# A change to a kernel

A Trainium2 kernel in Tile. Each change is traced through the code before it is run; then its result is given, and at the end why.

## The inputs

The reference program's inputs, by name, type and shape:

~~~text
x: float32 [4, 56, 56, 256]
L0_conv_wq: float32 [256, 256]
L0_conv_bq: float32 [256]
L0_conv_wk: float32 [256, 256]
L0_conv_bk: float32 [256]
L0_conv_wv: float32 [256, 256]
L0_conv_bv: float32 [256]
L0_conv_wo: float32 [256, 256]
L0_conv_bo: float32 [256]
L1_conv_global_feat: float32 [8, 256]
L1_conv_pos: float32 [8, 1024, 3]
L1_conv_W_adj: float32 [256, 256]
L1_conv_W_aff: float32 [256, 256]
L1_conv_b_aff: float32 [256]
L1_conv_ln_gamma: float32 [256]
L1_conv_ln_beta: float32 [256]
L2_conv_w_qkv: float32 [256, 768]
L2_conv_b_qkv: float32 [768]
L2_conv_w_proj: float32 [256, 256]
L2_conv_b_proj: float32 [256]
L2_conv_rpb0: float32 [4, 13, 13]
L2_conv_rpb1: float32 [4, 13, 13]
L3_conv_qkv_weight: float32 [768, 256]
L3_conv_qkv_bias: float32 [768]
L3_conv_proj_weight: float32 [256, 256]
L3_conv_proj_bias: float32 [256]
L3_conv_rel_bias_table: float32 [169, 8]
L3_conv_rel_index: int32 [2401]
~~~

## The kernel

This version passes the check below. Parts that the changes do not touch are left out, as marked.

~~~python
from contextlib import ExitStack, contextmanager
import numpy as np
import concourse.bass as bass
import concourse.tile as tile
from concourse import mybir
from concourse._compat import with_exitstack
from concourse.masks import make_identity
FP = mybir.dt.float32
I32 = mybir.dt.int32
AF = mybir.ActivationFunctionType
ALU = mybir.AluOpType
AX = mybir.AxisListType
PSUM = bass.MemoryType.PSUM
NIMG = 4
S = 56
T = S * S
C = 256
P = 128
CC = C // P
HD = 32
NH = 8
SCALE = HD ** -0.5
NCH = 7
CH = T // NCH
QT = 112
NT = T // QT
PAD = S + 6
KP = 2 * PAD
G2 = S // 2
WN = 49
WC = 8 * WN
# ... lines 32 to 34 left out
NEG = -1e30
SUM_MAX = 1e15
TR, TC = 8, 14
NTC = S // TC
# ... lines 39 to 48 left out
QT2 = TR2 * TC
WC2 = TR2 * S
NSB = S // (2 * TR2)
# ... lines 52 to 83 left out
    ok = (dr >= 0) & (dr <= 6) & (dc >= 0) & (dc <= 6)
# ... lines 85 to 89 left out
    for a, b, i, j, r0, nr, c0, n, rows, first, at in types:
# ... lines 91 to 109 left out
    pr, pc = np.divmod(np.arange(QT), G2)
# ... lines 111 to 115 left out
    m3 = np.full((98, 4, 98), NEG, f)
# ... lines 117 to 130 left out
def fused_blocks(ctx: ExitStack, tc: tile.TileContext, d: dict, watch=None):
    nc = tc.nc
    out = d["out"]
    const = ctx.enter_context(tc.tile_pool(name="const", bufs=1))
    psum = None
    @contextmanager
    def psum_banks():
        nonlocal psum
        with tc.tile_pool(name="psum", bufs=2, space=PSUM, reuse_waits="tile") as psum:
            yield
        psum = None
    dram = ctx.enter_context(tc.tile_pool(name="dram", bufs=1, space=bass.MemoryType.DRAM))
    def ps_s():
        return psum.tile([P, 2, 512], FP, tag="s", name="ps_s")
    def ps_t():
        return psum.tile([P, 512], FP, tag="t", name="ps_t")
    def ps_m():
        return psum.tile([P, 512], FP, tag="m", name="ps_m")
    xT = const.tile([P, CC, T], FP, name="xT")
# ... lines 150 to 161 left out
    wqkv3, wp3 = weight("wqkv3", 3 * C), weight("wp3", C)
    vec = const.tile([P, 10, CC], FP, name="vec")
    nc.scalar.dma_start(out=vec, in_=d["vec"])
    bk0, bo0, bk2, bp2, bk3, bp3, adj = (vec[:, i, :] for i in range(7))
    qbias = const.tile([P, 3, CC], FP, name="qbias")
    nc.vector.tensor_scalar_mul(qbias, vec[:, 7:10, :], SCALE)
    bc = const.tile([P, 6, C], FP, name="bc")
    nc.scalar.dma_start(out=bc, in_=d["bc"].rearrange("(o n) c -> o n c", o=1).to_broadcast([P, 6, C]))
    bv0, bv2, bv3, baff, gamma, beta = (bc[:, i, :] for i in range(6))
    if not watch:
        real = const.tile([KP, 3], FP, name="real")
        nc.scalar.dma_start(out=real, in_=d["c_real"])
        bv0p = const.tile([KP, 3, C], FP, name="bv0p")
        for i in range(3):
            nc.vector.tensor_scalar_mul(bv0p[:, i, :], bv0[:KP], real[:, i:i + 1])
    ident = const.tile([P, P], FP, name="ident")
    make_identity(nc, ident)
    ndiag = const.tile([QT, QT], FP, name="ndiag")
    nc.vector.tensor_scalar_mul(ndiag, ident[:QT, :QT], NEG)
    ones = const.tile([P, P], FP, name="ones")
    nc.vector.memset(ones, 1.0)
    mhalf = const.tile([P, CC], FP, name="mhalf")
    nc.vector.memset(mhalf, -0.5)
    group = const.tile([P, P], FP, name="group")
    nc.scalar.dma_start(out=group, in_=d["c_group"])
    if not watch:
        m0 = const.tile([QT, 1, 8 * PAD], FP, name="m0")
        nc.scalar.dma_start(out=m0[:, 0, :], in_=d["c_m0"])
    if not watch:
        m1 = const.tile([QT, 4, 8, S], FP, name="m1")
        m1e = const.tile([QT, 4, 12, S], FP, name="m1e")
# ... lines 193 to 199 stand in the diff
            width = src.shape[2]
            flip = sp.tile([QT, QT], FP, tag=f"flip{n}", name="flip")
            nc.scalar.dma_start(out=flip, in_=d[f"c_flip{n}"])
            mk = sp.tile([QT, mask.shape[1]], FP, tag="mk", name="mk", bufs=2)
            nc.scalar.dma_start(out=mk, in_=mask)
            for h in range(4):
                hank = sp.tile([QT, nk, n], FP, tag="hank", name="hank", bufs=4)
                for qr in range(rows_q):
                    nc.sync.dma_start(
                        out=hank[qr * n:(qr + 1) * n],
                        in_=bass.AP(src.tensor, src[h, first - qr, 0].offset, [[1, n], [width, nk], [1, n]]))
                step = 512 // n
                for k in range(0, nk, step):
                    kk = min(step, nk - k)
                    pm = ps_m()
                    nc.tensor.matmul(pm[:QT, :kk * n], lhsT=flip, rhs=hank[:, k:k + kk, :],
                                     start=True, stop=True)
                    mv = mk.rearrange("p (k c) -> p k c", c=n)
                    mv = mv.to_broadcast([QT, kk, n]) if mv.shape[1] == 1 else mv[:, k:k + kk, :]
                    nc.vector.tensor_tensor(dst[:, h, k:k + kk, :],
                                            pm[:QT, :kk * n].rearrange("p (k c) -> p k c", c=n), mv, ALU.add)
        if not watch:
# ... lines 222 to 227 left out
        idx = sp.tile([P, WN * WN], I32, name="idx")
        nc.scalar.dma_start(out=idx, in_=d["relidx"].to_broadcast([P, WN * WN]))
        idxf = sp.tile([P, WN, WN], FP, name="idxf")
        nc.vector.tensor_copy(idxf.rearrange("p a b -> p (a b)"), idx)
        row = sp.tile([P, 2], I32, name="row")
        nc.gpsimd.iota(row, pattern=[[P, 2]], base=0, channel_multiplier=1)
        rowf = sp.tile([P, 2], FP, name="rowf")
        nc.vector.tensor_copy(rowf, row)
        hot = sp.tile([P, 2, WN, 98], FP, name="hot")
        tab = sp.tile([P, 2, NH], FP, name="tab")
        nc.scalar.dma_start(out=tab[:, 0], in_=d["table"][:P])
        nc.scalar.dma_start(out=tab[:NR - P, 1], in_=d["table"][P:])
# ... lines 240 to 246 stand in the diff
            for a, n in ((0, P), (1, NR - P)):
                nc.tensor.matmul(pb[:98, k * NH:(k + 1) * NH], lhsT=hot[:n, a, k, :], rhs=tab[:n, a, :],
                                 start=(a == 0), stop=(a == 1))
        base = sp.tile([98, NH, WN], FP, name="base")
# ... lines 251 to 261 stand in the diff
        gst = pool.tile([P, CC, 2], FP, name="gn_gst")
        dv = pool.tile([P, CC], FP, name="gn_dv")
        for h in range(CC):
            for c in range(NCH):
                nc.vector.bn_stats(out=st[:, h, c, :], in_=xT[:, h, c * CH:(c + 1) * CH])
            nc.vector.bn_aggr(out=mv[:, h, :], in_=st[:, h].rearrange("p a b -> p (a b)"))
        pm = ps_m()
        nc.tensor.matmul(pm[:, :CC], lhsT=group, rhs=mv[:, :, 0], start=True, stop=True)
        nc.vector.tensor_copy(gst[:, :, 0], pm[:, :CC])
        nc.vector.tensor_tensor(dv, mv[:, :, 0], gst[:, :, 0], ALU.subtract)
        nc.vector.tensor_tensor(dv, dv, dv, ALU.mult)
        nc.vector.tensor_tensor(dv, dv, mv[:, :, 1], ALU.add)
        pv = ps_m()
        nc.tensor.matmul(pv[:, :CC], lhsT=group, rhs=dv, start=True, stop=True)
# ... lines 276 to 282 stand in the diff
    def project(w, col, rhs, n):
        pm = ps_m()
        for h in range(CC):
            nc.tensor.matmul(pm[:, :n], lhsT=w[:, h, col:col + P], rhs=rhs(h),
                             start=(h == 0), stop=(h == CC - 1))
        return pm[:, :n]
    def evac(i, dst, src):
        if i % 2:
            nc.vector.tensor_copy(dst, src)
        else:
            nc.scalar.copy(dst, src)
    def attend(pool, width, head, units, po, sums):
        q, k, mask, v = units
        nk = mask.shape[2]
        s = ps_s()
        for j in range(2):
            nc.tensor.matmul(s[:QT, j, :nk], lhsT=q(head + j), rhs=k(head + j), start=True, stop=True)
        lg = pool.tile([QT, 2, width], FP, tag="lg", name="lg", bufs=3)
        lv = lg[:, :, :nk]
        nc.vector.tensor_tensor(lv, s[:QT, :, :nk], mask, ALU.add)
        nm = pool.tile([QT, 2], FP, tag="nm", name="nm", bufs=4)
        nc.vector.tensor_reduce(nm, lv, AX.X, ALU.max, negate=True)
        for j in range(2):
            nc.scalar.activation(lv[:, j], lv[:, j], AF.Exp, bias=nm[:, j:j + 1], scale=1.0,
                                 accum_out=sums[:, head + j:head + j + 1])
# ... lines 308 to 321 left out
    def finish_tile(pool, po, sums, n, store):
        rs = pool.tile([P, NH], FP, tag="rs", name="rs", bufs=2)
# ... lines 324 to 333 left out
    def out_project(w, bias, attn, g, half=None):
# ... lines 335 to 340 left out
    def layer0():
        with tc.tile_pool(name="l0", bufs=1) as big, tc.tile_pool(name="l0w", bufs=2) as pool, psum_banks():
            gst = group_stats(big)
            kT = big.tile([P, CC, PAD, PAD], FP, name="kT0")
# ... lines 345 to 351 left out
                xn = pool.tile([P, CC, 8, PAD], FP, tag="xn", name="xn0")
# ... lines 353 to 372 left out
            for g in range(NCH):
                xn = pool.tile([P, CC, 8 * PAD], FP, tag="xn", name="xnq0")
                qT = pool.tile([P, CC, CH], FP, tag="q", name="q0")
                attn = pool.tile([P, CC, CH], FP, tag="attn", name="attn0")
# ... lines 377 to 395 left out
    def attend_quads(pool, units):
        def logits(w):
            nk, nq, nu = w["nk"], w["nq"], len(w["pieces"])
            w["first"]()
            w["e"] = []
            s = [psum.tile([P, 2, 512], FP, tag=f"s{a}", name="ps_sq", bufs=1) for a in range(2)]
            for u, (k, q, *_) in enumerate(w["pieces"]):
                for j in range(4):
                    nc.tensor.matmul(s[j // 2][:nk, j % 2, u * nq:(u + 1) * nq], lhsT=k(j), rhs=q(j),
                                     start=True, stop=True)
            for a in range(2):
                e = pool.tile([P, 2, w["width"]], FP, tag=f"e{a}", name=f"e{a}", bufs=2)
                ev, sv = e[:nk, :, :nu * nq], s[a][:nk, :, :nu * nq]
                if a == 0:
                    nc.vector.tensor_tensor(ev, sv, w["mask"].to_broadcast([nk, 2, nu * nq]), ALU.add)
                    nc.scalar.activation(ev, ev, AF.Exp)
                else:
                    nc.scalar.activation(ev, sv, AF.Exp)
                    nc.gpsimd.tensor_tensor(ev, ev, w["emask"].to_broadcast([nk, 2, nu * nq]), ALU.mult)
                w["e"].append(e)
        def products(w):
            nk, nq = w["nk"], w["nq"]
            for k in range(2):
                for u, (_, _, v, start, stop) in enumerate(w["pieces"]):
                    po = w["o"](k, u)
                    for j in range(4):
                        nc.tensor.matmul(
                            po[j * HD:(j + 1) * HD], lhsT=ones[:nk, :HD] if k else v(j),
                            rhs=w["e"][j // 2][:nk, j % 2, u * nq:(u + 1) * nq], start=start, stop=stop)
            w["done"]()
        held = None
        for w in units:
            logits(w)
            w["fill"]()
            if held:
                products(held)
            held = w
        products(held)
    def spread(units, steps):
        n = len(units)
        for i, w in enumerate(units):
            mine = steps[i * len(steps) // n:(i + 1) * len(steps) // n]
# ... lines 438 to 443 stand in the diff
        with tc.tile_pool(name="l0", bufs=1) as big, tc.tile_pool(name="l0w", bufs=2) as pool, psum_banks():
            gst = group_stats(big)
            m0t = big.tile([P, 2, width], FP, name="m0t")
            for a in range(2):
                nc.sync.dma_start(out=m0t[:, a, :], in_=d["c_m0t"][a])
            outside = big.tile([P, 9, QT], FP, name="outside")
            nc.sync.dma_start(out=outside, in_=d["c_outside"].rearrange("(o n) q -> o n q", o=1).to_broadcast([P, 9, QT]))
            kE = big.tile([P, CC, 2, S, 17], FP, name="kE0")
            kI = big.tile([P, CC, 2, S, 20], FP, name="kI0")
            vd = dram.tile([T, C], FP, name="vd0")
            q, attns = {}, {}
            def project_rows(g):
                xn = pool.tile([P, CC, CH], FP, tag="xn", name="xn0")
                for h in range(CC):
                    normalise(xn[:, h, :], xT[:, h, g * CH:(g + 1) * CH], gst, h)
                qT = q[g] = pool.tile([P, CC, CH], FP, tag="q", name="q0", bufs=3)
                v = pool.tile([QT, 4, C], FP, tag="v", name="v0", bufs=1)
                def values(a):
                    pm = ps_m()
                    for j in range(2):
                        k = 2 * a + j
                        for h in range(CC):
                            nc.tensor.matmul(pm[:QT, j * C:(j + 1) * C], lhsT=xn[:, h, k * QT:(k + 1) * QT],
                                             rhs=wv0[:, h, :], start=(h == 0), stop=(h == CC - 1))
                    nc.vector.tensor_tensor(
                        v[:, 2 * a:2 * a + 2, :], pm[:QT, :].rearrange("p (j c) -> p j c", c=C),
                        bv0[:QT].rearrange("p (o c) -> p o c", o=1).to_broadcast([QT, 2, C]), ALU.add)
                    if a == 1:
                        nc.sync.dma_start(out=vd[g * CH:(g + 1) * CH, :].rearrange("(k p) c -> p k c", p=QT), in_=v)
                def keys(m):
                    pm = project(wk0, m * P, lambda h: xn[:, h, :], CH)
                    rows = pm.rearrange("p (r c) -> p r c", c=S)
                    for i in range(NTC):
                        c0, n = key_range(i, TC)
                        dst = (kE if i in (0, NTC - 1) else kI)[:, m, i // 2, TR * g:TR * (g + 1), :]
                        nc.scalar.activation(dst, rows[:, :, c0:c0 + n], AF.Identity, bias=bk0[:, m:m + 1])
                def queries(m):
                    pm = project(wq0, m * P, lambda h: xn[:, h, :], CH)
                    nc.scalar.activation(
                        qT[:, m, :].rearrange("p (t r c) -> p t r c", t=NTC, c=TC),
                        pm.rearrange("p (r t c) -> p t r c", t=NTC, c=TC),
                        AF.Identity, bias=qbias[:, 0, m:m + 1], scale=SCALE)
                return [lambda f=f, m=m: f(m) for f in (values, keys, queries) for m in range(2)]
            def quads(g, t):
                ty = (tile_type(g, NCH), tile_type(t, NTC))
                (r0, nr), (c0, n) = key_range(g, TR), key_range(t, TC)
                _, _, _, _, _, _, rows, first, at = by_type[ty]
                nk, nu = rows * n, len(first)
                kk = (kE if t in (0, NTC - 1) else kI)[:, :, t // 2].rearrange("p q r c -> p q (r c)")
                box = {}
                def gather():
                    box["v"] = pool.tile([P, 3, C], FP, tag="vp", name="vp0", bufs=3)
                    for u, k0 in enumerate(first):
                        src = vd[(r0 + k0) * S:, :]
                        nc.sync.dma_start(out=box["v"][:nk, u, :], in_=bass.AP(
                            src.tensor, vd[(r0 + k0) * S + c0, 0].offset, [[S * C, rows], [C, n], [1, C]]))
                def output(hq, k):
                    if hq + k == 0:
                        box["o"] = psum.tile([P, 512], FP, tag="o", name="ps_o")
                    return box["o"][:, (2 * hq + k) * QT:(2 * hq + k + 1) * QT]
                def finish():
                    pv = box["o"][:, :4 * QT].rearrange("p (q k c) -> p q k c", q=CC, c=QT)
                    rs = pool.tile([P, CC, QT], FP, tag="rs", name="rs0")
                    if ty == (1, 1):
                        nc.vector.reciprocal(rs, pv[:, :, 1, :])
                    else:
                        nc.vector.tensor_tensor(
# ... lines 511 to 517 stand in the diff
                        rs.rearrange("p q (r c) -> p q r c", c=TC), ALU.mult)
                def quad(hq):
                    def piece(u):
                        k0 = (r0 + first[u]) * n
                        return (lambda j: kk[j * HD:(j + 1) * HD, hq, k0:k0 + nk],
                                lambda j: q[g][j * HD:(j + 1) * HD, hq, t * QT:(t + 1) * QT],
                                lambda j: box["v"][:nk, u, (4 * hq + j) * HD:(4 * hq + j + 1) * HD],
                                u == 0, u == nu - 1)
                    return dict(
                        pieces=[piece(u) for u in range(nu)], nk=nk, nq=QT, width=3 * QT,
                        mask=m0t[:nk, 0:1, at:at + nu * QT], emask=m0t[:nk, 1:2, at:at + nu * QT],
                        o=lambda k, u: output(hq, k) if u == 0 else box["o"][:, (2 * hq + k) * QT:(2 * hq + k + 1) * QT],
                        first=no_step, done=no_step)
                a, b = quad(0), quad(1)
                a["first"], b["done"] = gather, finish
                return [a, b]
            def stream():
                for g in range(NCH):
                    steps = project_rows(g + 2) if g + 2 < NCH else [no_step] * 2
                    if g:
                        steps[2:2] = [lambda m=m: out_project(wo0, bo0, attns[g - 1], g - 1, m) for m in range(CC)]
                    attns[g] = pool.tile([P, CC, CH], FP, tag="attn", name="attn0")
                    yield from spread([w for t in range(NTC) for w in quads(g, t)], steps)
            for g in range(2):
                for step in project_rows(g):
                    step()
            attend_quads(pool, stream())
            out_project(wo0, bo0, attns[NCH - 1], NCH - 1)
    def layer1():
        with tc.tile_pool(name="l1", bufs=1) as big, tc.tile_pool(name="l1w", bufs=2) as pool, psum_banks():
            gst = group_stats(big)
# ... lines 549 to 617 left out
                mv = pool.tile([QT, 2], FP, tag="mv", name="mv1")
# ... lines 619 to 635 left out
        with tc.tile_pool(name="l2", bufs=1) as big, tc.tile_pool(name="l2w", bufs=2) as pool, psum_banks():
# ... lines 637 to 648 left out
                xn = pool.tile([P, CC, 10 * S], FP, tag="xn", name="xn2")
# ... lines 650 to 690 left out
                xn = pool.tile([P, CC, 10 * S], FP, tag="xn", name="xnq2")
                q1 = pool.tile([P, CH], FP, tag="q1", name="q1")
                q2 = pool.tile([P, 2, 2, 4, G2], FP, tag="q2", name="q2")
                attn = pool.tile([P, CC, CH], FP, tag="attn", name="attn2")
# ... lines 695 to 750 left out
    def layer2_direct():
        (types1, w1), (types2, w2) = window_types(S), window_types(G2)
        with tc.tile_pool(name="l2", bufs=1) as big, tc.tile_pool(name="l2w", bufs=2) as pool, psum_banks():
# ... lines 754 to 763 left out
            def project_rows(c):
                xn = pool.tile([P, CC, WC2], FP, tag="xn", name="xn2")
# ... lines 766 to 771 left out
                def values(a):
                    pm = ps_m()
                    for j in range(2):
                        k = 2 * a + j
                        for h in range(CC):
                            nc.tensor.matmul(pm[:QT2, j * C:(j + 1) * C], lhsT=xn[:, h, k * QT2:(k + 1) * QT2],
                                             rhs=wqkv2[:, h, 2 * C:], start=(h == 0), stop=(h == CC - 1))
                    nc.vector.tensor_tensor(
                        v[:, 2 * a:2 * a + 2, :], pm[:QT2, :].rearrange("p (j c) -> p j c", c=C),
                        bv2[:QT2].rearrange("p (o c) -> p o c", o=1).to_broadcast([QT2, 2, C]), ALU.add)
                    if a == 1:
                        nc.sync.dma_start(out=vd[c * WC2:(c + 1) * WC2, :].rearrange("(k p) c -> p k c", p=QT2), in_=v)
                def keys(m):
                    pm = project(wqkv2, C + m * P, lambda h: xn[:, h, :], WC2)
                    rows = pm.rearrange("p (r c) -> p r c", c=S)
                    act = lambda o, i: nc.scalar.activation(o, i, AF.Identity, bias=bk2[:, m:m + 1])
                    if m == 0:
                        for i in range(NTC):
                            c0, n = window_range(i, TC, S)
                            dst = (kE if i in (0, NTC - 1) else kI)[:, i // 2]
                            act(dst[:, TR2 * c:TR2 * (c + 1), :], rows[:, :, c0:c0 + n])
                    else:
                        for a in range(2):
                            r = (a - TR2 * c) % 2
                            i0 = (TR2 * c + r) // 2
                            i1 = i0 + (TR2 - r + 1) // 2
                            for t in range(2):
                                src = rows[:, r::2, 22 * t:22 * t + 34].rearrange("p i (j b) -> p b i j", b=2)
                                act(k2[:, a, t, :, i0:i1, :], src)
                def queries(m):
                    pm = project(wqkv2, m * P, lambda h: xn[:, h, :], WC2)
                    nc.scalar.activation(qc[:, m, :], pm, AF.Identity, bias=qbias[:, 1, m:m + 1], scale=SCALE)
                return [lambda f=f, m=m: f(m) for f in (values, keys, queries) for m in range(2)]
            def quads(g, i):
                box = {}
                grids = lambda a: a.rearrange("p (i a j b) -> p a b i j", a=2, b=2, j=G2)
                def quad(m):
# ... lines 809 to 814 left out
                    _, _, _, _, rows, first, at = types[tile_type(y, n // TR2), tile_type(t, n // TC)]
                    (r0, _), (c0, nc_) = window_range(y, TR2, n), window_range(t, TC, n)
                    at += at0
                    nk, nu = rows * nc_, len(first)
                    if m == 0:
# ... lines 820 to 822 left out
                        v0, sr, sc = (r0 * S + c0) * C, S * C, C
                    else:
                        kk = k2[:, a, t, b].rearrange("p r c -> p (r c)")
                        qq = grids(q[g][:, 1, :])[:, a, b, :, t * TC:(t + 1) * TC]
                        v0, sr, sc = ((2 * r0 + a) * S + 2 * c0 + b) * C + P, 2 * S * C, 2 * C
                    def gather():
                        box[m] = pool.tile([P, 3, P], FP, tag="vp", name="vp2", bufs=3)
                        for u, k0 in enumerate(first):
                            src = vd[:, :]
                            nc.sync.dma_start(out=box[m][:nk, u, :], in_=bass.AP(
                                src.tensor, src.offset + v0 + k0 * sr, [[sr, rows], [sc, nc_], [1, P]]))
                    def output(k, u):
                        if m + k + u == 0:
                            box["o"] = psum.tile([P, 512], FP, tag="o", name="ps_o")
                        return box["o"][:, (2 * m + k) * QT2:(2 * m + k + 1) * QT2]
                    def piece(u):
                        k0 = (r0 + first[u]) * nc_
                        return (lambda j: kk[j * HD:(j + 1) * HD, k0:k0 + nk],
                                lambda j: qq[j * HD:(j + 1) * HD],
                                lambda j: box[m][:nk, u, j * HD:(j + 1) * HD], u == 0, u == nu - 1)
                    return dict(
                        pieces=[piece(u) for u in range(nu)], nk=nk, nq=QT2, width=3 * QT2,
                        mask=bias[:nk, 0:2, at:at + nu * QT2], emask=bias[:nk, 2:4, at:at + nu * QT2],
                        o=output, first=gather, done=finish if m else no_step)
                def finish():
# ... lines 848 to 855 stand in the diff
                                :, i // NTC, :, i % NTC * TC:(i % NTC + 1) * TC]),
                            (1, grids(attns[g][:, 1, :])[:, a, b, :, t * TC:(t + 1) * TC])):
                        nc.vector.tensor_tensor(
                            dst, pv[:, m, 0, :].rearrange("p (r c) -> p r c", c=TC),
                            rs[:, m, :].rearrange("p (r c) -> p r c", c=TC), ALU.mult)
                return [quad(0), quad(1)]
            def project_out(g):
                def step(m, y):
                    sl = slice(y * WC2, (y + 1) * WC2)
                    pm = project(wp2, m * P, lambda h: attns[g][:, h, sl], WC2)
                    xs = xT[:, m, (2 * g + y) * WC2:(2 * g + y + 1) * WC2]
                    nc.vector.scalar_tensor_tensor(xs, pm, bp2[:, m:m + 1], xs, ALU.add, ALU.add)
                return [lambda m=m, y=y: step(m, y) for y in range(2) for m in range(CC)]
            def stream():
                for g in range(NSB):
                    steps = [f for c in (2 * g + 3, 2 * g + 4) if c < 2 * NSB for f in project_rows(c)]
                    if g:
                        steps = [no_step] * (not steps) + steps
                        steps[1:1] = project_out(g - 1)
                    attns[g] = pool.tile([P, CC, 2 * WC2], FP, tag="attn", name="attn2")
                    yield from spread([w for i in range(8) for w in quads(g, i)], steps)
            for c in range(3):
                for step in project_rows(c):
                    step()
            attend_quads(pool, stream())
            for step in project_out(NSB - 1):
                step()
    def layer3(store_rows):
        with tc.tile_pool(name="l3", bufs=1) as big, tc.tile_pool(name="l3w", bufs=2) as pool, psum_banks():
            gst = group_stats(big)
            for wr in range(8):
                rows = [(0, 7, 7 * wr + 3)] if wr < 7 else [(0, 4, S - 4), (4, 3, 0)]
                def pieces(win, h):
                    for i0, n, r0 in rows:
                        img = xT[:, h, r0 * S:(r0 + n) * S].rearrange("p (r c) -> p r c", c=S)
# ... lines 891 to 894 left out
                xn = pool.tile([P, CC, WC], FP, tag="xn", name="xn3")
# ... lines 896 to 898 left out
                qT = pool.tile([P, CC, WC], FP, tag="q", name="q3")
                kT = pool.tile([P, CC, WC], FP, tag="k", name="k3")
# ... lines 901 to 918 left out
                ty = 2 * (wr == 7)
                for head in range(0, NH, 2):
# ... lines 921 to 929 left out
                    mk = m3[:, :, head:head + 2, :]
# ... lines 931 to 933 left out
                    nc.vector.tensor_tensor(lg[:, :, 3, :], sv[:, :, 3, :], mk[:, ty + 1], ALU.add)
                    mx = pool.tile([98, 2, 4, 1], FP, tag="mx", name="mx3")
                    nc.vector.tensor_reduce(mx.rearrange("p j w o -> p j (w o)"), lg, AX.X, ALU.max)
                    nc.gpsimd.tensor_tensor(lg, lg, mx.to_broadcast([98, 2, 4, 98]), ALU.subtract)
                    nc.scalar.activation(lg, lg, AF.Exp)
                    nc.vector.tensor_reduce(sums[:, :, head:head + 2].rearrange("p w j -> p j w"), lg, AX.X, ALU.add)
                    for j in range(2):
# ... lines 941 to 944 left out
                        at = pool.tile([98, WC], FP, tag="at", name="at3", bufs=3)
                        evac(j, at, pt[:98, :WC])
                        for p in range(4):
                            nc.tensor.matmul(po[p // 2][:98, (p % 2) * C + h * HD:(p % 2) * C + (h + 1) * HD],
                                             lhsT=at[:, p * 98:(p + 1) * 98], rhs=v[:, p, h * HD:(h + 1) * HD],
                                             start=True, stop=True)
                attn = pool.tile([P, CC, WC], FP, tag="attn", name="attn3")
                for p in range(4):
                    finish_tile(pool, po[p // 2][:98, (p % 2) * C:(p % 2 + 1) * C], sums[:, p, :], 98,
                                lambda h, src: evac(h, attn[:, h, p * 98:(p + 1) * 98], src))
                for m in range(CC):
                    pm = project(wp3, m * P, lambda h: attn[:, h, :], WC)
                    pr = pool.tile([P, WC], FP, tag="pr", name="pr3")
                    nc.scalar.activation(pr, pm, AF.Identity, bias=bp3[:, m:m + 1])
                    for w, x in pieces(pr.rearrange("p (w i j) -> p w i j", i=7, j=7), m):
# ... lines 960 to 965 stand in the diff
                              in_=xT[:, :, r0 * S:(r0 + n) * S])
            if b + 1 < NIMG:
                load_rows(b + 1, r0, n)
        if watch:
# ... lines 970 to 992 stand in the diff
    qr, qc = np.divmod(np.arange(QT2), TC)
    for i, j, (r0, _), (c0, nc_), rows, first, at in types.values():
        y, x = TR2 * i + qr, TC * j + qc
        y0, x0 = np.clip(y - 3, 0, n - 7), np.clip(x - 3, 0, n - 7)
        kr, kc = np.divmod(np.arange(rows * nc_), nc_)
        for u, k0 in enumerate(first):
            ky, kx = (r0 + k0 + kr)[:, None], (c0 + kc)[:, None]
            ok = (ky >= y0) & (ky <= y0 + 6) & (kx >= x0) & (kx <= x0 + 6)
            if u:
                ok &= (k0 + kr >= first[u - 1] + rows)[:, None]
            a, b = np.nonzero(ok)
            m[a, :, at + u * QT2 + b] = rpb[:, (ky - y)[a, b] + 6, (kx - x)[a, b] + 6].T
    return m
def _arrays(i):
# ... lines 1007 to 1009 left out
    g["x"] = f(np.asarray(i["x"]).reshape(NIMG, T, C).transpose(0, 2, 1))
# ... lines 1011 to 1015 left out
    g["wqkv3"] = f(np.asarray(i["L3_conv_qkv_weight"]).T)
    g["wp3"] = f(np.asarray(i["L3_conv_proj_weight"]).T)
# ... lines 1018 to 1024 left out
        g[f"rpb{k}"] = f(np.pad(np.asarray(i[f"L2_conv_rpb{k}"]), ((0, 0), (0, 0), (n - 7, n - 7))))
    g["bias2"] = f(np.concatenate([_bias2(np.asarray(i[f"L2_conv_rpb{k}"]), n) for k, n in ((0, S), (1, G2))], axis=2))
    g["table"] = f(i["L3_conv_rel_bias_table"])
    g["relidx"] = f(np.asarray(i["L3_conv_rel_index"]).reshape(1, WN * WN))
    g.update(_constants())
    return g
def _build(arrays):
    import concourse.bacc as bacc
    nc = bacc.Bacc("TRN2", target_bir_lowering=False, num_devices=1)
    d = {n: nc.dram_tensor("in_" + n, a.shape, mybir.dt.from_np(a.dtype), kind="ExternalInput").ap()
         for n, a in arrays.items()}
    d["out"] = nc.dram_tensor("out_x", (NIMG, C, T), FP, kind="ExternalOutput").ap()
    with tile.TileContext(nc) as tc:
# ... lines 1038 to 1044 stand in the diff
                unsafe(tc, wp, watch, flag)
            again = nc.values_load(flag)
            with tc.If(again > 0):
                fused_blocks(tc, d)
    return nc
def kernel(**inputs):
    from concourse.bass_utils import run_bass_kernel_spmd
    arrays = _arrays(inputs)
    nc = _build(arrays)
    r = run_bass_kernel_spmd(nc, [{"in_" + n: a for n, a in arrays.items()}], core_ids=[0])
    y = np.asarray(r.results[0]["out_x"])
    return np.ascontiguousarray(y.transpose(0, 2, 1)).reshape(NIMG, S, S, C)
~~~

## The check

Each version is built for the chip and then run in the instruction-level simulator with its race detector on. The run must end, and the outputs must be finite and agree with the reference within bounds. A version can fail by a data race, a semaphore race, a deadlock, NaN or inf, wrong values, a read of memory that it has not written, or a refusal by the build. The simulator fills memory that was never written with NaN and refuses most reads of bytes that still belong to an earlier tile. Tile gives a tile its slot at its first write; tiles of one tag take their slots in the order in which the code first writes them, while other ready work may be reordered; a deadlock over slots is found when the kernel is built.

## Change 1, to the kernel above

~~~diff
--- before.py
+++ after.py
@@ -193,7 +193,10 @@
         m2 = const.tile([QT, 4, 10, G2], FP, name="m2")
         m2first = const.tile([QT, 4, 7, G2], FP, name="m2first")
         m2last = const.tile([QT, 4, 7, G2], FP, name="m2last")
-    m3 = const.tile([98, 4, NH, 98], FP, name="m3")
+    if watch:
+        m3d = dram.tile([98, 2, NH, 4, 98], FP, name="m3d")
+    else:
+        m3 = const.tile([98, 4, NH, 98], FP, name="m3")
     with tc.tile_pool(name="setup", bufs=1) as sp, psum_banks():
         def toeplitz(dst, src, n, rows_q, first, mask):
             nk = dst.shape[2]
@@ -240,7 +243,7 @@
         for a, n in ((0, P), (1, NR - P)):
             for w in range(2):
                 nc.vector.tensor_scalar(
-                    hot[:n, a, :, w * WN:(w + 1) * WN], idxf[:n].rearrange("p q k -> p k q"),
+                    hot[:n, a, :, w * WN:(w + 1) * WN], idxf[:n] if watch else idxf[:n].rearrange("p q k -> p k q"),
                     rowf[:n, a:a + 1], None, ALU.is_equal)
         pb = ps_m()
         for k in range(WN):
@@ -251,11 +254,20 @@
         nc.vector.tensor_copy(base, pb[:98, :WN * NH].rearrange("p (k h) -> p h k", h=NH))
         t3 = sp.tile([98, 4, 98], FP, name="t3")
         nc.scalar.dma_start(out=t3, in_=d["c_m3"])
+        if watch:
+            m3 = sp.tile([98, 2, NH, 4, 98], FP, name="m3t")
         for ty in range(4):
             for w in range(2):
                 sl = slice(w * WN, (w + 1) * WN)
-                nc.vector.tensor_tensor(
-                    m3[:, ty, :, sl], base, t3[:, ty:ty + 1, sl].to_broadcast([98, NH, WN]), ALU.add)
+                for pair in ([3] if ty % 2 else range(3)) if watch else [None]:
+                    nc.vector.tensor_tensor(
+                        m3[:, ty // 2, :, pair, sl] if watch else m3[:, ty, :, sl],
+                        base, t3[:, ty:ty + 1, sl].to_broadcast([98, NH, WN]), ALU.add)
+        if watch:
+            for a in range(2):
+                mv = m3[:, a].rearrange("p (q j) w k -> p q j (w k)", j=4)[:, :, 2:4]
+                nc.scalar.activation(mv, mv, AF.Exp)
+            nc.sync.dma_start(out=m3d, in_=m3)
     def group_stats(pool):
         st = pool.tile([P, CC, NCH, 6], FP, name="gn_st")
         mv = pool.tile([P, CC, 2], FP, name="gn_mv")
@@ -276,7 +288,8 @@
         nc.vector.tensor_scalar_add(dv, pv[:, :CC], GN_EPS)
         nc.gpsimd.tensor_tensor(gst[:, :, 1], dv, mhalf, ALU.pow)
         if watch:
-            nc.gpsimd.tensor_tensor(watch[1], watch[1], gst, ALU.add)
+            w = watch[1].rearrange("p (h a) -> p h a", h=CC)
+            nc.gpsimd.tensor_tensor(w, w, gst, ALU.add)
         return gst
     def normalise(dst, src, gst, h):
         nc.vector.tensor_scalar(dst, src, gst[:, h, 0:1], gst[:, h, 1:2], ALU.subtract, ALU.mult)
@@ -438,6 +451,9 @@
             w["fill"] = lambda mine=mine: [f() for f in mine]
             yield w
     no_step = lambda: None
+    def seen(rs):
+        w = watch[0][:, :rs.shape[1]]
+        nc.gpsimd.tensor_tensor(w, w, rs, ALU.add)
     def layer0_direct():
         *types, width = tile_types()
         by_type = {(a, b): rest for a, b, *rest in types}
@@ -511,7 +527,7 @@
                             rs, pv[:, :, 1, :],
                             outside[:, 3 * ty[0] + ty[1]:3 * ty[0] + ty[1] + 1, :].to_broadcast([P, CC, QT]), ALU.add)
                         nc.vector.reciprocal(rs, rs)
-                    nc.gpsimd.tensor_tensor(watch[0], watch[0], rs, ALU.add)
+                    seen(rs.rearrange("p q c -> p (q c)"))
                     nc.vector.tensor_tensor(
                         attns[g].rearrange("p q (r t c) -> p q t r c", t=NTC, c=TC)[:, :, t],
                         pv[:, :, 0, :].rearrange("p q (r c) -> p q r c", c=TC),
@@ -848,8 +864,7 @@
                     pv = box["o"][:, :4 * QT2].rearrange("p (q k c) -> p q k c", q=CC, c=QT2)
                     rs = pool.tile([P, CC, QT2], FP, tag="rs", name="rs2")
                     nc.vector.reciprocal(rs, pv[:, :, 1, :])
-                    w = watch[0][:, :, :QT2]
-                    nc.gpsimd.tensor_tensor(w, w, rs, ALU.add)
+                    seen(rs.rearrange("p q c -> p (q c)"))
                     (a, b), t = divmod(i // 2, 2), i % 2
                     for m, dst in (
                             (0, attns[g][:, 0, :].rearrange("p (y r c) -> p y r c", y=2, c=S)[
@@ -960,6 +975,94 @@
                         nc.gpsimd.tensor_tensor(x, x, w, ALU.add)
                 for _, n, r0 in rows:
                     store_rows(r0, n)
+    def layer3_direct(b, store_rows):
+        with tc.tile_pool(name="l3", bufs=1) as big, tc.tile_pool(name="l3w", bufs=2) as pool, psum_banks():
+            gst = group_stats(big)
+            m3 = big.tile([98, 2, NH, 4 * 98], FP, name="m3l")
+            nc.sync.dma_start(out=m3, in_=m3d.rearrange("p a h w k -> p a h (w k)"))
+            qkv, attns = {}, {}
+            def image_rows(wr):
+                return [(0, 7, 7 * wr + 3)] if wr < 7 else [(0, 4, S - 4), (4, 3, 0)]
+            def parts(wr, win, h):
+                win = win.rearrange("p (w i j) -> p w i j", i=7, j=7)
+                for i0, n, r0 in image_rows(wr):
+                    img = xT[:, h, r0 * S:(r0 + n) * S].rearrange("p (r c) -> p r c", c=S)
+                    yield (win[:, 0:7, i0:i0 + n, :].rearrange("p w i j -> p i w j"),
+                           img[:, :, 3:52].rearrange("p r (w j) -> p r w j", j=7))
+                    yield win[:, 7, i0:i0 + n, 0:4], img[:, :, 52:56]
+                    yield win[:, 7, i0:i0 + n, 4:7], img[:, :, 0:3]
+            def project_rows(wr):
+                xn = pool.tile([P, CC, WC], FP, tag="xn", name="xn3")
+                for h in range(CC):
+                    for w, x in parts(wr, xn[:, h, :], h):
+                        normalise(w, x, gst, h)
+                qT = pool.tile([P, CC, WC], FP, tag="q", name="q3")
+                kT = pool.tile([P, CC, WC], FP, tag="k", name="k3")
+                v = pool.tile([98, 4, C], FP, tag="v", name="v3")
+                qkv[wr] = qT, kT, v
+                def keys(m):
+                    pm = project(wqkv3, C + m * P, lambda h: xn[:, h, :], WC)
+                    nc.scalar.activation(kT[:, m, :], pm, AF.Identity, bias=bk3[:, m:m + 1])
+                def queries(m):
+                    pm = project(wqkv3, m * P, lambda h: xn[:, h, :], WC)
+                    nc.scalar.activation(qT[:, m, :], pm, AF.Identity, bias=qbias[:, 2, m:m + 1], scale=SCALE)
+                def values(a):
+                    pm = ps_m()
+                    for j in range(2):
+                        p = 2 * a + j
+                        for h in range(CC):
+                            nc.tensor.matmul(pm[:98, j * C:(j + 1) * C], lhsT=xn[:, h, p * 98:(p + 1) * 98],
+                                             rhs=wqkv3[:, h, 2 * C:], start=(h == 0), stop=(h == CC - 1))
+                    nc.vector.tensor_tensor(
+                        v[:, 2 * a:2 * a + 2, :], pm[:98, :].rearrange("p (j c) -> p j c", c=C),
+                        bv3[:98].rearrange("p (o c) -> p o c", o=1).to_broadcast([98, 2, C]), ALU.add)
+                return [lambda f=f, m=m: f(m) for m in range(2) for f in (keys, queries, values)]
+            def quad(wr, hq):
+                qT, kT, v = qkv[wr]
+                box = {}
+                def output(k, u):
+                    if k + u == 0:
+                        box["o"] = psum.tile([P, 2, 512], FP, tag="o", name="ps_o", bufs=1)
+                    return box["o"][:, k, u * 98:(u + 1) * 98]
+                def finish():
+                    rs = pool.tile([P, WC], FP, tag="rs", name="rs3")
+                    nc.vector.reciprocal(rs, box["o"][:, 1, :WC])
+                    seen(rs)
+                    i = (b * 8 + wr) * 2 + hq
+                    nc.vector.scalar_tensor_tensor(attns[wr][:, hq, :], box["o"][:, 0, :WC], 1.0, rs, ALU.mult, ALU.mult,
+                                                   accum_out=watch[2][:, i:i + 1])
+                def piece(u):
+                    sl = slice(u * 98, (u + 1) * 98)
+                    hr = lambda j: slice(j * HD, (j + 1) * HD)
+                    return (lambda j: kT[hr(j), hq, sl], lambda j: qT[hr(j), hq, sl],
+                            lambda j: v[:, u, (4 * hq + j) * HD:(4 * hq + j + 1) * HD], True, True)
+                mk = m3[:, wr // 7, 4 * hq:4 * hq + 4, :]
+                return dict(pieces=[piece(u) for u in range(4)], nk=98, nq=98, width=WC, mask=mk[:, 0:2, :],
+                            emask=mk[:, 2:4, :], o=output, first=no_step, done=finish)
+            def project_out(wr):
+                def step(m):
+                    pm = project(wp3, m * P, lambda h: attns[wr][:, h, :], WC)
+                    pr = pool.tile([P, WC], FP, tag="pr", name="pr3")
+                    nc.scalar.activation(pr, pm, AF.Identity, bias=bp3[:, m:m + 1])
+                    for w, x in parts(wr, pr, m):
+                        nc.gpsimd.tensor_tensor(x, x, w, ALU.add)
+                    if m == CC - 1:
+                        for _, n, r0 in image_rows(wr):
+                            store_rows(r0, n)
+                return [lambda m=m: step(m) for m in range(CC)]
+            def stream():
+                for wr in range(8):
+                    steps = project_rows(wr + 1) if wr < 7 else [no_step] * 2
+                    if wr:
+                        n = len(steps) // 2 + 1
+                        steps[n:n] = project_out(wr - 1)
+                    attns[wr] = pool.tile([P, CC, WC], FP, tag="attn", name="attn3")
+                    yield from spread([quad(wr, hq) for hq in range(CC)], steps)
+            for step in project_rows(0):
+                step()
+            attend_quads(pool, stream())
+            for step in project_out(7):
+                step()
     for b in range(NIMG):
         def store_rows(r0, n):
             nc.sync.dma_start(out=out[b].rearrange("(h p) t -> p h t", p=P)[:, :, r0 * S:(r0 + n) * S],
@@ -970,23 +1073,26 @@
             layer0_direct()
             layer1()
             layer2_direct()
+            layer3_direct(b, store_rows)
         else:
             layer0()
             layer1()
             layer2()
-        layer3(store_rows)
+            layer3(store_rows)
 def unsafe(tc, pool, watch, flag):
     nc = tc.nc
-    t = pool.tile([P, 4], FP, name="bounds")
+    n = len(watch)
+    t = pool.tile([P, n + 2], FP, name="bounds")
     for i, w in enumerate(watch):
-        nc.vector.tensor_reduce(t[:, i:i + 1], w, AX.XY, ALU.add)
-    nc.vector.tensor_scalar(t[:, 0:2], t[:, 0:2], SUM_MAX, None, ALU.is_le)
-    nc.vector.tensor_tensor(t[:, 2:3], t[:, 0:1], t[:, 1:2], ALU.mult)
-    nc.vector.memset(t[:, 3:4], 1.0)
+        nc.vector.tensor_reduce(t[:, i:i + 1], w, AX.X, ALU.add)
+    nc.vector.tensor_tensor(t[:, :n], t[:, :n], t[:, :n], ALU.mult)
+    nc.vector.tensor_scalar(t[:, :n], t[:, :n], SUM_MAX ** 2, None, ALU.is_le)
+    nc.vector.tensor_reduce(t[:, n:n + 1], t[:, :n], AX.X, ALU.min)
+    nc.vector.memset(t[:, n + 1:], 1.0)
     with tc.tile_pool(name="psum_end", bufs=1, space=PSUM) as ps:
-        n = ps.tile([1, 1], FP, name="n_safe")
-        nc.tensor.matmul(n, lhsT=t[:, 2:3], rhs=t[:, 3:4], start=True, stop=True)
-        nc.vector.tensor_scalar(flag, n, P - 0.5, None, ALU.is_lt)
+        ok = ps.tile([1, 1], FP, name="n_safe")
+        nc.tensor.matmul(ok, lhsT=t[:, n:n + 1], rhs=t[:, n + 1:], start=True, stop=True)
+        nc.vector.tensor_scalar(flag, ok, P - 0.5, None, ALU.is_lt)
 def _bias2(rpb, n):
     types, width = window_types(n)
     m = np.full((P, 4, width), NEG, np.float32)
@@ -1038,7 +1144,7 @@
         with tc.tile_pool(name="flag", bufs=1) as pool:
             flag = pool.tile([1, 1], I32, name="flag")
             with tc.tile_pool(name="watch", bufs=1) as wp:
-                watch = [wp.tile([P, CC, n], FP, name=f"watch{n}") for n in (QT, 2)]
+                watch = [wp.tile([P, n], FP, name=f"watch{n}") for n in (WC, 2 * CC, 2 * NIMG * 8)]
                 for w in watch:
                     nc.vector.memset(w, 0.0)
                 fused_blocks(tc, d, watch)
~~~

### Trace

**Step 1. Hunks.**
- `m3d`: with `watch`, a DRAM tile [98,2,8,4,98] replaces the resident SBUF `m3`.
- `hot`: with `watch`, the index matrix is compared untransposed.
- Setup mask: `m3t` in `sp`, pair loop, Exp on half the heads, DMA to `m3d`.
- `group_stats`: `watch[1]` is now flat and viewed as [P,2,2].
- `seen(rs)`: adds into a prefix of `watch[0]`; used in layers 0, 2 and 3.
- `layer3_direct`: new; PSUM tags s0, s1, m, o; pool tags xn, q, k, v, rs, attn, pr, e0, e1.
- Image loop: `layer3` moves to the else branch.
- `unsafe`: three bounds, squared, min, matmul.
- `_build`: watch widths 392, 4, 64.

**Step 2. Who defines m3.** With `watch`, `m3 = sp.tile(...)` precedes the writes. `layer3` closes over that name but is no longer called on that path. `layer3_direct` assigns its own `m3`. Without `watch`, `m3` is the const tile and nothing names `m3d`. No name is read before it is bound.

**Step 3. Orientation of the bias.** Logits in `attend_quads` put keys on partitions (`lhsT=k(j)`). The new `hot[r,a,k',q'] = (idx[k',q']==r)`. The matmul over `hot[:n,a,k,:]` leaves on partition q' the value table[idx[k',q']], that is query k', key q'. Hence `base[key,h,query]`, as needed. Both operands are [n,49,49]. The mask `t3` is used without transposing, so it must be symmetric in query and key. Its generator is mostly left out; only the NEG fill of a [98,4,98] array is printed. A mask that allows two tokens of one window and one shift region is symmetric, but the printed lines do not prove it.

**Step 4. Is every word of m3t written before Exp?** ty=0 writes a=0 pairs 0,1,2; ty=1 writes a=0 pair 3; ty=2 writes a=1 pairs 0..2; ty=3 writes a=1 pair 3. Both halves `sl` cover 98 columns and all 8 heads are in the operand. The destination is [98,8,49], equal to `base` and the broadcast. Exp takes heads 2,3 and 6,7 through [98,2,2,392]. Entries near -1e30 become 0, so they stay finite. The whole tile then goes to DRAM and returns as [98,2,8,392] in the same element order. The read follows the write of the same DRAM tile, whose dependency Tile tracks.

**Step 5. Space.** `m3t` has 2*8*4*98*4 = 25088 bytes. The setup pool also holds `hot` 38416, `idx` and `idxf` 9604 each, and small tiles, near 86 KB, while const loses 12544 bytes. Some const lines are left out, but the visible ones (xT 25088, `bc` 6144, weights of a few KB each) leave wide room below 208 KiB. Layer 3 holds 25088 plus roughly 50 KB of doubled tiles.

**Step 6. PSUM.** s0 and s1 take two banks each with bufs=1: four. `m` with two buffers: two. `o` is [P,2,512] with bufs=1: two. The sum is eight, and no `ps_t` or `ps_s` is called in this layer. Each logits matmul ends at column 392 or below inside one 512-word bank. The four row tiles j=0..3 write four different banks, which satisfies the Trainium skill's PSUM rule about different row tiles. Output products use quadrant j by partition; K is 98 there. Every product has start and stop true, so no open sum can lose its bits.

**Step 7. Unit contents.** For wr=0, hq=0: pieces u=0..3, `sl` 0:98 up to 294:392. `mk` is m3[:,0,0:4,:], split into raw heads 0,1 and exponentiated heads 2,3, matching a=0 ADD and a=1 MULT. For wr=3, a is 0; for wr=7, `wr // 7` gives 1, types 2 and 3. Head 4hq+j lands on partitions 32j of chunk hq, as `wp3` expects. All 392 columns of both `o` banks are written before `finish`.

**Step 8. Can v run out of slots?** Tag v has two buffers. At wr=1 the steps are keys0, queries0, values0, keys1, out0, out1, queries1, values1, with n=4 for the insertion. Two units take four each. So in the fill of quad(1,0), values0 first writes v(2), needing the slot of v(0). The held quad(0,1) reads v(0) only in `products(held)`, later in the code. Is this a cycle? The product needs e(0,1), v(0) and the `o` slot, which quad(0,0)'s `finish` gives back. None depends on v(2). values0 holds one m slot; keys1 uses the other and frees it through ScalarE. The next m users come later and are not inputs of the product. Only the VectorE evacuation of values0 is unready; the product and its `finish` are ready work and may be scheduled ahead. The same holds for v(7) at wr=6. This closes if the scheduler passes the unready write, and it is the narrowest point of the change.

**Step 9. Other rotating tiles.** q and k of wr-1 are last read by logits(wr-1,1), traced before the fill that writes wr+1. e0 and e1 hold the current and the held unit: two. attn(wr) is first written after project_out(wr-2), which sits in the second fill of wr-1. project_out(wr-1) starts at index 4, in the second fill, after held's `finish` has written attns[wr-1]. At wr=7 the steps are no, no, out0, out1, also split two and two. At wr=0 there are six steps and no output.

**Step 10. xT rows.** project_rows(7) reads rows 52..55 and 0..2; outputs 0..6 write only rows 3..51. project_rows(wr+1) never reads rows that project_out(wr-1) changed. The stores follow m=1, so both chunks are updated, and the reload follows the store on tracked bytes. `parts` maps w 0..6 to columns 3..51 and window 7 to 52..55, 0..2; shapes agree.

**Step 11. Operands.** `scalar_tensor_tensor` has one PSUM tensor and `rs` in SBUF, both starting at partition 0. `accum_out` has a private column i, from 0 to (3*8+7)*2+1 = 63 of 64. In layer 3, GpSimd instructions touch `e`, `emask`, `rs`, `watch`, `pr`, xT and, in `group_stats`, `gst`, `dv` and `mhalf`, all in SBUF. `seen` takes 224 columns in layer 0, 392 in layer 3, and 2*QT2 in layer 2, where the old `[:, :, :QT2]` on a QT-wide tile bounds it to 224. The watch tiles are zeroed first.

**Step 12. Guard.** n=3, t is [P,5]. Columns 0..2 are squared and compared with 1e30, column 3 is their minimum, column 4 is 1. The matmul yields 128 when safe, so the flag is 0. NaN would fail `is_le`. The squared third sum handles negatives. Names watch392, watch4 and watch64 differ.

**Step 13. Weighing.** No certain fault was found. The riskiest access is the early first write of v(wr+1); it closes because `products(held)` needs nothing from that write and can go first. Mask symmetry and the builder's acceptance of `accum_out` remain unseen. The forecast is a pass.

Verdict before the run: it passes the check (chance of passing: 80 in 100).

### Result

The version passed the check.

## Why change 1 passed

A near version read memory that it had not written, or went out of bounds:

~~~text
RuntimeError: Attempt to read data for sbuf tensor attn3_10169 (id: 1041) accessed memory that's potentially conflicting with
  - kE2_7100 (line 775, id: 777)
~~~

From that version to this one:

~~~diff
--- before.py
+++ after.py
@@ -1055,5 +1055,5 @@
                     steps = project_rows(wr + 1) if wr < 7 else [no_step] * 2
                     if wr:
-                        n = len(steps) // 2
+                        n = len(steps) // 2 + 1
                         steps[n:n] = project_out(wr - 1)
                     attns[wr] = pool.tile([P, CC, WC], FP, tag="attn", name="attn3")
~~~

The easiest place to break is the moment `project_out(wr - 1)` is traced. In `attend_quads` the order is `logits(w)`, `w["fill"]()`, `products(held)`. So the fill of quad(wr,0) comes before `finish` of quad(wr-1,1), the only writer of `attns[wr-1][:, 1, :]`. `step(m)` reads both chunks of `attns[wr]`.

For wr 1 to 6, six steps plus two make eight, four per unit. `n = len(steps) // 2 + 1` is 4, so both outputs open the second fill, after that `finish`. For wr=7, n is 2: two `no_step`, then both outputs.

The near version's `len(steps) // 2` gives 3, and 1 at wr=7. The first output then lands in the first fill, ahead of the writer. Its message says that a read of `attn3_10169` meets bytes of `kE2_7100`, a layer 2 tile: chunk 1 was still unwritten. The message does not name the instruction; likely it is the `wp3` matmul of output step 0 at wr=1.

The deciding rule, that most reads of bytes still belonging to an earlier tile are refused, comes from the stated check, and the message shows one such refusal. Tile orders a read after writes already traced; it cannot order it after a later one.

On a chip. No chip run of this version is shown, and a pass in the simulator leaves that open.

The trace in hindsight. The forecast was right. Step 9 decided it: "project_out(wr-1) starts at index 4, in the second fill, after held's `finish` has written attns[wr-1]", with wr=7 checked as well. Step 13 nevertheless ranked the v slot as riskiest. Step 3 left mask symmetry to unprinted lines, and step 8 rested on a guess that the scheduler passes the unready write; the pass settles both for this build and this data, as it does the acceptance of `accum_out`.

To carry over. When steps are interleaved into a pipeline that holds one unit back, compute which fill each consumer falls in, for a middle and the last trip, and check that the held unit's last write is traced before it.
